# A change to a kernel

A Trainium2 kernel in raw Bass. Each change is traced through the code before it is run; then its result is given, and at the end why.

## The inputs

From the reference program:

~~~python
kernel_name = 'mk_xattn_seq_d1_seqx_r2_9f31bb'
~~~

The reference program's inputs, by name, type and shape:

~~~text
x: float32 [16, 512, 512]
ctx_1024: float32 [16, 512, 512]
L0_xattn_wq: float32 [512, 512]
L0_xattn_wk: float32 [512, 512]
L0_xattn_wv: float32 [512, 512]
L0_xattn_bq: float32 [512]
L0_xattn_bk: float32 [512]
L0_xattn_bv: float32 [512]
L0_xattn_wo: float32 [512, 512]
L0_xattn_bo: float32 [512]
L0_xattn_ln1_g: float32 [512]
L0_xattn_ln1_b: float32 [512]
L0_xattn_ln2_g: float32 [512]
L0_xattn_ln2_b: float32 [512]
L0_xattn_w1: float32 [512, 2048]
L0_xattn_b1: float32 [2048]
L0_xattn_w2: float32 [2048, 512]
L0_xattn_b2: float32 [512]
~~~

## The kernel

This version passes the check below. Parts that the changes do not touch are left out, as marked.

~~~python
from contextlib import ExitStack
import concourse.bass as bass
from concourse import mybir
from concourse.alu_op_type import AluOpType as ALU
ACT = mybir.ActivationFunctionType
F32 = mybir.dt.float32
F32R = mybir.dt.float32r
BF16 = mybir.dt.bfloat16
P = 128
EPS = 1e-5
MASKED = 3.0e38
# ... lines 12 to 48 stand in the diff
            for job, at in jobs:
                if job == "R" and first and g == 0 or job == "B" and not first or job[0] == "O" and first:
                    continue
                if last and (job[0] == "X" or job in ("Q0", "K0", "V0a")):
                    continue
                done = 0
                for k, n in at.items():
                    steps[TG * g + k].append((job, done, done + n))
                    done += n
# ... lines 58 to 60 left out
    with ExitStack() as ctx:
        def sb(name, shape, dt=F32):
            return ctx.enter_context(nc.sbuf_tensor(name, shape, dt))
        def pb(name):
            return ctx.enter_context(nc.psum_tensor(name, [P, 512], F32))
        def sem(name):
            return ctx.enter_context(nc.semaphore(name))
# ... lines 68 to 70 left out
        bqs = sb("bqs", [P, NG])
        bo_row = sb("bo_row", [P, D])
        xt = sb("xt", [P, QT, D])
        xnT_hi = sb("xnT_hi", [P, KT, S], F32R)
        xnT_lo = sb("xnT_lo", [P, KT, S], F32R)
        c_raw = sb("c_raw", [P, 2, S])
        cT_hi = sb("cT_hi", [P, KT, S], F32R)
        cT_lo = sb("cT_lo", [P, KT, S], F32R)
        st_hi = sb("st_hi", [P, 2, S], F32R)
# ... lines 80 to 108 stand in the diff
        raw_in = [sem(f"raw_in{i}") for i in range(4)]
# ... lines 110 to 124 stand in the diff
        bn_ok, mv_ok, ve_ok, rstd_ok, xn_ok, c_hi_ok, c_done, res_ok = (
            sem(n) for n in ("bn_ok", "mv_ok", "ve_ok", "rstd_ok", "xn_ok", "c_hi_ok", "c_done", "res_ok"))
        def jobs_of(steps):
            order, ends = [], {}
            for n, slot in enumerate(steps):
                for job, first, _ in slot:
                    if first == 0:
                        order.append((job, n // TG))
                    ends[job, n // TG] = n
            return order, ends
        class Iteration:
# ... lines 136 to 143 left out
            def bank(self, job, g):
                return (self.start + self.place(job, g)) % BANKS_D
            def done(self, job, g):
                return self.b * self.per_batch + (self.start + self.place(job, g) + 1)
            def bank_wait(self, job, g):
                return self.b * (self.per_batch // BANKS_D) + ((self.start + self.place(job, g)) // BANKS_D + 1)
            def bank_read(self, job, g):
                return self.b * (self.per_batch // BANKS_D) + ((self.start + self.place(job, g)) // BANKS_D + 2)
# ... lines 152 to 155 left out
        pro = Iteration(0, 0, [[(job, 0, COUNT[job[0]])] for job in PRO], first=True)
# ... lines 157 to 172 left out
        def _(sp):
            def one(view, b):
                return view[bass.ds(b, 1)].rearrange("o p t d -> p (o t) d")
            def load_c(m, fb):
                sp.dma_start(c_raw[:, fb % 2, :], one(c_v, m)[:, fb, :]).then_inc(c_in[fb % 2], 16)
            def stack_parts(it, w, job, g, par, G):
                def copy(part, src):
                    sp.dma_start(stack[32 * part:32 * part + 32, par, w, :, :].bitcast(F32),
                                 src[:, w, :].bitcast(F32)).then_inc(stacked, 16)
                sp.wait_ge(qk_hi, G * 2 + (w + 1))
                for part in ((0, 1), (0, 2))[w]:
                    copy(part, st_hi)
                sp.wait_ge(d_free[it.bank(job, g)], it.bank_read(job, g))
                copy(2 - w, st_lo)
            sp.sem_inc(stored, 16)
            sp.dma_start(vec[:], vecs).then_inc(vec_in, 16)
            sp.dma_start(xt[:], one(x_v, 0)).then_inc(x_in, 16)
# ... lines 190 to 197 left out
            sp.dma_start(bo_row[:], bo.partition_broadcast(P)).then_inc(bo_in, 16)
# ... lines 199 to 201 left out
            load_c(0, 3)
            sp.wait_ge(scaled, KT)
            sp.wait_ge(bias_mm, 1)
            load_weight(3)
            for w, job in enumerate(("Q0", "K0")):
# ... lines 207 to 221 stand in the diff
                b = it.b
                if it.tail:
                    for t in range(QT):
                        store(it, t)
                    return
                if not it.last:
                    sp.wait_ge(c_done, b * 4 + 4)
                    load_c(b + 1, 0)
                    load_c(b + 1, 1)
# ... lines 231 to 237 stand in the diff
                else:
                    sp.wait_ge(stored, b * 64 + 16)
                if not it.last:
                    sp.dma_start(xt[:], one(x_v, b + 1)).then_inc(x_in, 16)
                stacks(it, 2)
                if not it.last:
# ... lines 244 to 247 left out
                    sp.wait_ge(dense, it.done("X3", 2))
                sp.dma_start(xt[:], one(x_v, b)).then_inc(res_in, 16)
# ... lines 250 to 252 left out
            sp.wait_ge(stored, 64 * B + 16)
        @block.tensor
        def _(pe):
# ... lines 256 to 259 left out
            def dense_step(it, job, g, i, j):
                kind, bank = job[0], bank_d[it.bank(job, g)]
                if i == 0:
                    pe.wait_ge(d_free[it.bank(job, g)], it.bank_wait(job, g))
                if kind == "X":
                    t, m = int(job[1]), (0 if it is pro else it.b + 1)
                    pe.wait_ge(xn_ok, m * QT + (t + 1))
                    for f in range(KT):
                        mm = pe.transpose(bank[:, P * f:P * f + P], xt[:, t, P * f:P * f + P], ident[:])
                elif kind == "B":
                    pe.wait_ge(bvx_ok, 1)
                    pe.wait_ge(raw_in[3], 16)
                    for kt in range(KT):
# ... lines 273 to 282 stand in the diff
                        pe.wait_ge(wo_lo_done, 1)
                    if i == 0 and job == "O0":
                        pe.wait_ge(oT_done, it.b * NG + 1)
                    if i == 0 and job == "Q0":
                        for m in range(QT - BANKS_D, QT):
                            x, xg = f"X{m}", 0 if it is pro else 2
                            pe.wait_ge(d_free[it.bank(x, xg)], it.bank_read(x, xg))
                    for n in range(i, j):
                        tile, at = divmod(n, 12)
                        kt, part = divmod(at, 3)
                        if job == "K0" and part == 0:
                            pe.wait_ge(c_done, (0 if it is pro else it.b * 4 + 4) + (kt + 1))
                        cols, out = slice(P * t, P * t + P), bank[:]
                        if kind == "Q":
                            left, right, rows = w_of[0], xnT, slice(0, S)
                        elif kind == "K":
                            left, right, rows = w_of[1], cT, slice(0, S)
                        elif kind == "V":
                            left, right = cT, w_of[2]
                            cols = slice(P * (2 * t + tile), P * (2 * t + tile) + P)
                            rows = slice(HALF * "ab".index(job[2]), HALF * "ab".index(job[2]) + HALF)
# ... lines 304 to 317 stand in the diff
                off = 0
                for qt in qts:
                    w = P * (qt + 1)
                    mm = pe.matmul(bank_s[n % BANKS_S][:, off:off + w], stack[0:96, g % 2, 0, r, P * qt:P * qt + P],
# ... lines 322 to 363 stand in the diff
                        for kt in range(KT):
# ... lines 365 to 404 stand in the diff
            def layer_norm_stats(m, t):
                if t == 0:
                    dve.wait_ge(x_in, m * 16 + 16)
                V.bn_stats(stats[:, t, :], xt[:, t, :]).then_inc(bn_ok, 1)
                if t < QT - 1:
                    return
                for t in range(QT):
                    dve.wait_ge(bn_ok, m * QT + (t + 1))
                    dve.sem_inc(carriers, 1)
                    V.bn_aggr(mv[:, t, :], stats[:, t, :]).then_inc(mv_ok, 1)
                dve.wait_ge(mv_ok, m * QT + QT)
                V.tensor_scalar(ve[:], mv[:, :, 1], EPS, None, ALU.add).then_inc(ve_ok, 1)
            def normalise(m, t):
                if t == 0:
                    dve.wait_ge(rstd_ok, m + 1)
                V.tensor_scalar(xt[:, t, :], xt[:, t, :], mv[:, t, 0:1], rstd[:, t:t + 1],
                                ALU.subtract, ALU.mult).then_inc(xn_ok, 1)
            def x_low(it, job, g, m):
                t = int(job[1])
                dve.wait_ge(x_hi, m * QT + (t + 1))
                cols = slice(P * t, P * t + P)
                V.tensor_tensor(xnT_lo[:, :, cols], bank_d[it.bank(job, g)][:].rearrange("p (f c) -> p f c", f=KT),
                                xnT_hi[:, :, cols].bitcast(F32), ALU.subtract).then_inc(d_free[it.bank(job, g)], 1)
            def qk_low(it, job, g, G):
                w, hg, bank = "QK".index(job[0]), int(job[1]), it.bank(job, g)
                dve.wait_ge(qk_hi, G * 2 + (w + 1))
# ... lines 431 to 479 stand in the diff
            V.tensor_scalar(bqs[:], bqs[:], -SCALE, None, ALU.mult).then_inc(scaled, 1)
            weight_low(1, w_lo_done)
            dve.wait_ge(scaled, KT + 1)
            qk_low(pro, "Q0", 0, 0)
            weight_low(2, w_lo_done)
            qk_low(pro, "K0", 0, 0)
            weight_low(3, wo_lo_done)
            dve.wait_ge(consts, 2)
# ... lines 488 to 504 stand in the diff
                        for t in range(QT):
                            if k == STATS_AT[t]:
                                layer_norm_stats(it.b + 1, t)
                        for t in range(QT):
                            if k == NORMALISE_AT[t]:
                                normalise(it.b + 1, t)
                    for job, jg in it.ended(n - 1):
                        if job[0] in "QK":
                            qk_low(it, job, jg, it.b * NG + (jg + 1))
                    for job, jg in it.ended(n):
                        if job == "B":
                            dve.wait_ge(dense, it.done(job, jg))
                            dve.wait_ge(bo_in, 16)
                            V.tensor_tensor(bo_row[:], bank_d[it.bank(job, jg)][:], bo_row[:],
                                            ALU.add).then_inc(d_free[it.bank(job, jg)], 1)
                        if job[0] == "O":
                            t, bank = int(job[1]), it.bank(job, jg)
                            dve.wait_ge(dense, it.done(job, jg))
                            dve.wait_ge(res_ok, it.b * QT + (t + 1 - QT))
                            V.tensor_tensor(xt[:, t, :], bank_d[bank][:], xt[:, t, :],
                                            ALU.add).then_inc(d_free[bank], 1)
            over_batches(dve, body)
        @block.scalar
        def _(act):
            A = nc.scalar
            def x_high(it, job, g):
                t = int(job[1])
                act.wait_ge(dense, it.done(job, g))
                A.copy(xnT_hi[:, :, P * t:P * t + P],
                       bank_d[it.bank(job, g)][:].rearrange("p (f c) -> p f c", f=KT)).then_inc(x_hi, 1)
            def qk_high(it, job, g, G):
                w, hg, bank = "QK".index(job[0]), int(job[1]), it.bank(job, g)
                act.wait_ge(dense, it.done(job, g))
                if it is not pro:
                    act.wait_ge(stacked, G * 96)
                bias = bqs[:, hg:hg + 1] if w == 0 else vec[:, 3, hg:hg + 1]
                A.activation(st_hi[:, w, :], bank_d[bank][:], ACT.Identity, bias=bias,
                             scale=1.0).then_inc(qk_hi, 1)
            def v_copy(it, job, g):
                t, half, bank = int(job[1]), "ab".index(job[2]), it.bank(job, g)
# ... lines 545 to 570 stand in the diff
                    act.wait_ge(dense, it.done("O3", 1))
                A.copy(oT_hi[:, g % NG, :], rT[:]).then_inc(oT_hi_ok, 1)
# ... lines 573 to 582 stand in the diff
            weight_high(2)
# ... lines 584 to 604 stand in the diff
                        if job[0] == "V":
                            v_copy(it, job, jg)
            over_batches(act, body)
        @block.gpsimd
        def _(pool):
            G_ = nc.gpsimd
            def context(m, fb):
# ... lines 612 to 629 stand in the diff
                                 op=ALU.subtract).then_inc(oT_done, 1)
            pool.sem_inc(oT_done, 1)
# ... lines 632 to 671 stand in the diff
    F = w1.shape[1]
    KT = D // P
    QT = S // P
    C = S // 2
    assert D == S and F == 4 * D and KT == 4
# ... lines 677 to 680 left out
    ADDS = [(0, "C11"), (0, "C12"), (0, "C22"), (1, "C11"), (1, "C12"), (1, "C22")]
# ... lines 682 to 694 left out
    with ExitStack() as ctx:
        def sb(name, shape, dt=F32):
            return ctx.enter_context(nc.sbuf_tensor(name, shape, dt))
        def pb(name):
            return ctx.enter_context(nc.psum_tensor(name, [P, 512], F32))
        def sem(name):
            return ctx.enter_context(nc.semaphore(name))
# ... lines 702 to 709 left out
        sums = sb("s_sums", [P, 4, C])
# ... lines 711 to 717 left out
        ident = sb("identb", [P, P])
# ... lines 719 to 726 left out
        bank_t = pb("bank_t")
        def x_bank(f):
            return [bank_t, bank_z2, bank_y2, bank_t][f]
        carriers = sem("carriersb")
        vec_in, b2_in = sem("vecb_in"), sem("b2_in")
        raw_in = [sem(f"rawb_in{i}") for i in range(4)]
        xn_in, xr_in, b_in, b_stored, stored = (sem(n) for n in ("xn_in", "xr_in", "b_in", "b_stored", "out_stored"))
        ready, consts = sem("readyb"), sem("constsb")
# ... lines 735 to 757 left out
        def g_block(d, name):
            rows, cols = "C1 C2".split().index(name[:2]), "12".index(name[2])
# ... lines 760 to 781 left out
        def _(sp):
# ... lines 783 to 809 left out
            def body(c, ph, first, last, ahead=False):
# ... lines 811 to 843 left out
                to = x_v if ph == 0 else out_v
# ... lines 845 to 859 left out
        def _(pe):
            def x_transpose(m, f, bank):
                if f == 0:
                    pe.wait_ge(xn_ok, m * QT + QT)
                for t in range(QT):
                    mm = pe.transpose(bank[:, P * t:P * t + P], xn[:, t, P * f:P * f + P], ident[:])
# ... lines 866 to 872 left out
            def layer1(c, ph, first, d, at_place):
# ... lines 874 to 897 left out
                for m in range(2):
                    cols = slice(P * (2 * d + m), P * (2 * d + m) + P)
                    for kt in range(2):
                        mm = block_product(bank[:, C * m:C * m + C], w1_hi[:, at_place, kt, cols],
# ... lines 902 to 904 left out
            def layer2(c, ph, first, k):
# ... lines 906 to 923 left out
                for h in range(2):
# ... lines 925 to 927 left out
                    for kt in (2 * h, 2 * h + 1):
                        for t in range(2):
                            rows = slice(P * t, P * t + P)
                            mm = block_product(bank[:, C * t:C * t + C], a_hi[:, k % 2, kt, rows],
# ... lines 932 to 959 left out
        def _(dve):
            V = nc.vector
# ... lines 962 to 973 left out
            def normalise(m, t):
                if t == 0:
                    dve.wait_ge(rstd_ok, m + 1)
                V.tensor_scalar(xn[:, t, :], xn[:, t, :], mv[:, t, 0:1], rstd[:, t:t + 1],
                                ALU.subtract, ALU.mult).then_inc(xn_ok, 1)
            def low(out_, value, high, sem_):
                V.tensor_tensor(out_, value, high.bitcast(F32), ALU.subtract).then_inc(sem_, 1)
            def w1_parts(u, part, stage):
                q = w1_quarters(raw1[u])
                cols = slice(C * part, C * part + C)
# ... lines 984 to 1042 left out
            def add(c, d, name):
                place, bank, copy = {"C11": (2, bank_z, "P1"), "C12": (4, bank_y, "U2"), "C22": (5, bank_x[d], "P5")}[name]
# ... lines 1045 to 1215 left out
            def x_high(m, f, bank):
                act.wait_ge(x_t, m * KT + (f + 1))
                A.activation(hT[:, f, :], bank[:], ACT.Identity, bias=vec[:, KT + f:KT + f + 1],
                             scale=vec[:, f:f + 1]).then_inc(hT_ok, 1)
# ... lines 1220 to 1247 left out
            def copy(c, d, name):
                place, bank, to = {"P1": (0, bank_x[d], "C11"), "P5": (1, bank_y, "C22"), "U2": (3, bank_x[d], "C12")}[name]
                act.wait_ge(step1, at(c, STEPS, (d, place)))
                A.copy(g_block(d, to), bank[:].rearrange("p (m s) -> p m s", m=2)).then_inc(copied, 1)
# ... lines 1252 to 1372 left out
            def inverse_root(m):
                pool.wait_ge(ve_ok, m + 1)
                G_.tensor_tensor(out=rstd[:], in0=ve[:], in1=nhalf[:], op=ALU.pow).then_inc(rstd_ok, 1)
# ... lines 1376 to 1394 left out
    D = x.shape[-1]
# ... lines 1396 to 1422 left out
~~~

## The check

Each version is built for the chip and then run in the instruction-level simulator with its race detector on. The run must end, and the outputs must be finite and agree with the reference within bounds. A version can fail by a data race, a semaphore race, a deadlock, NaN or inf, wrong values, a read of memory that it has not written, or a refusal by the build. The simulator fills memory that was never written with NaN and refuses most reads of bytes that still belong to an earlier tile. The race detector takes semaphore waits and drains, with what follows from them, as order. Queue order serves between TensorE's matmuls and transposes, except in the row-tile case below; on another engine it does not order a compute instruction's write after an earlier compute instruction's read, whatever the distance. It also counts as data races, when nothing orders them, two engines on one PSUM bank and 32-partition quadrant, reads included; two matmuls from different row tiles of one tiling mode into one bank and quadrant; and two Pool instructions in which different Q7 cores both read or both write the same 16 partitions, the cores being counted from each operand's start partition. A wait on an engine's compute instruction covers its earlier compute instructions. Most reads of SBUF or PSUM bytes last written under another tensor's name are refused, padding included.

## Change 1, to the kernel above

~~~diff
--- before.py
+++ after.py
@@ -12,37 +12,41 @@
 HEADS = 16
 BANKS_S = 2
 BANKS_D = 3
-SLOTS_S = 4
-LAG = 3
-POS = [0, 1, 3, 2]
-def tile_of(k):
-    if k < 4:
-        return 0, k, (0, 1)
-    return 1, (k - 4) // 2, (2 + (k - 4) % 2,)
-ACT_MOVES = (5, 9, 11)
-def act_moves(k):
-    return k in ACT_MOVES
+SLOTS_S = 2
+BANKS_P = 2
+SCORES = [(r, qts) for p in (0, 2) for r, qts in
+          ((p, (0, 1)), (p + 1, (0, 1)), (p, (2,)), (p, (3,)), (p + 1, (2,)), (p + 1, (3,)))]
+MINIMA_AT = (7, 12)
+PROBS_AT = ((9, 10, 11), (14, 15, 16))
+PROBS = [(0, (0,)), (1, (0,)), (0, (1,)), (1, (1,)), (0, (2, 3)), (1, (2, 3))]
+KEY_AT = (0, 512, 896, 1152)
+MASKS = 4
+ADDS = 3
 def stage_a(nc, x, ctxT, wq, wk, wv, wo, vecs, bo, x1):
     B, S, D = x.shape
     HD = D // HEADS
     KT = D // P
     QT = S // P
     NG = HEADS // 4
-    TG = 12
-    TB = NG * TG
+    TG = 20
+    SG = len(SCORES)
+    TB = NG * SG
+    PG = 2 * (1 + len(PROBS))
     SCALE = float(HD) ** -0.5
     HALF = D // 2
-    COUNT = {"X": 4, "Q": 12, "K": 12, "V": 24, "R": 4, "O": 12, "B": 4}
+    COUNT = {"X": 4, "Q": 12, "K": 12, "V": 24, "R": 8, "O": 12, "B": 4}
     PRO = ["X0", "X1", "X2", "X3", "Q0", "K0", "V0a"]
+    Q_AT, K_AT = {0: 4, 1: 4, 2: 4}, {3: 4, 4: 4, 5: 4}
     BESIDE = [
-        [("B", {0: 4}), ("Q1", {0: 6, 1: 6}), ("K1", {2: 6, 3: 6}), ("R", {5: 4}), ("V1a", {6: 8, 7: 8, 8: 8}), ("O0", {10: 6, 11: 6})],
-        [("Q2", {0: 6, 1: 6}), ("K2", {2: 6, 3: 6}), ("R", {4: 4}), ("O1", {5: 12}), ("O2", {7: 12}), ("O3", {8: 6, 9: 6}), ("V0b", {10: 12, 11: 12})],
-        [("Q3", {0: 6, 1: 6}), ("K3", {2: 6, 3: 6}), ("R", {4: 4}), ("V1b", {5: 12, 6: 12}), ("X0", {7: 4}), ("X1", {8: 4}), ("X2", {9: 4}), ("X3", {10: 4})],
-        [("Q0", {0: 6, 1: 6}), ("K0", {2: 6, 3: 6}), ("R", {4: 4}), ("V0a", {6: 8, 7: 4, 8: 4, 9: 4, 10: 4})],
+        [("B", {0: 4}), ("Q1", Q_AT), ("K1", K_AT), ("R", {8: 8}), ("V1a", {9: 6, 10: 6, 11: 6, 12: 6}), ("O0", {14: 6, 15: 6}), ("O1", {16: 6, 17: 6})],
+        [("Q2", Q_AT), ("K2", K_AT), ("O2", {6: 6, 7: 6}), ("R", {8: 8}), ("V0b", {9: 6, 10: 6, 11: 6, 12: 6}), ("O3", {13: 6, 14: 6})],
+        [("Q3", Q_AT), ("K3", K_AT), ("V1b", {6: 8, 7: 8, 8: 8}), ("R", {8: 8}), ("X0", {15: 4}), ("X1", {16: 4}), ("X2", {17: 4}), ("X3", {18: 4})],
+        [("Q0", Q_AT), ("K0", K_AT), ("R", {8: 8}), ("V0a", {9: 6, 10: 6, 11: 6, 12: 6})],
     ]
-    TAIL = [("R", {5: 4}), ("O0", {8: 12}), ("O1", {9: 12}), ("O2", {10: 12}), ("O3", {11: 12})]
-    R_AT, PV1_AT, PV0_AT, O_PROD_AT, O_HIGH_AT, O_HIGH_LATE = 4, 5, 9, 6, 7, 10
-    STATS_AT, NORMALISE_AT = (1, 3, 4, 4), (5, 6, 6, 7)
+    TAIL = [("R", {8: 8}), ("O0", {14: 12}), ("O1", {15: 12}), ("O2", {16: 12}), ("O3", {17: 12})]
+    PV_AT, RECIP_AT, O_PROD_AT, O_HIGH_AT, O_HIGH_LATE = 6, 9, 10, 11, 16
+    STATS_AT, NORMALISE_AT = (8, 9, 10, 11), (13, 13, 14, 14)
+    CONTEXT_AT = ((2, 9), (3, 1))
     def beside(groups, first, last):
         steps = [[] for _ in range(TG * len(groups))]
         for g, jobs in enumerate(groups):
@@ -80,29 +84,27 @@
         st_lo = sb("st_lo", [P, 2, S], F32R)
         stack = sb("stack", [P, 2, 2, 4, S], F32R)
         v_sb = sb("v_sb", [P, QT, D])
-        sm = sb("sm", [P, SLOTS_S, 512])
-        pT = sb("pT", [P, 4, 1280])
+        prob = sb("prob", [P, 4 * 1280 + 4 * 384])
+        junk = sb("junk", [P, SLOTS_S, 512], BF16)
         rT = sb("rT", [P, 512])
         oT_hi = sb("oT_hi", [P, NG, S], F32R)
         oT_lo = sb("oT_lo", [P, NG, S], F32R)
         mask = sb("mask", [P, 512], BF16)
         ident = sb("ident", [P, P])
-        mins = sb("mins", [P, 2, 16])
-        sums = sb("sums", [P, 2, 16])
-        recips = sb("recips", [P, 2, 16])
+        ones = sb("ones", [P, HD])
+        mins = sb("mins", [P, 2, QT, 4])
         stats = sb("stats", [P, QT, 6])
         mv = sb("mv", [P, QT, 2])
         ve = sb("ve", [P, QT])
         rstd = sb("rstd", [P, QT])
         nhalf = sb("nhalf", [P, QT])
-        pT_flat = pT[:].rearrange("p a b -> p (a b)")
-        raw = [pT_flat[:, 0:KT * D], pT_flat[:, KT * D:2 * KT * D], sm[:].rearrange("p t n -> p (t n)"),
-               pT_flat[:, 0:KT * D]]
-        assert SLOTS_S * 512 == KT * D
+        pT = prob[:, 0:4 * 1280].rearrange("p (r c) -> p r c", r=4)
+        pre = prob[:, 4 * 1280:].rearrange("p (r c) -> p r c", r=4)
+        raw = [prob[:, KT * D * i:KT * D * i + KT * D] for i in (0, 1, 2, 0)]
         wq_scaled = v_sb[:].rearrange("p t n -> p (t n)")
         bvx = rT[:].rearrange("p (t m) -> p t m", t=KT)
         bank_s = [pb(f"bank_s{i}") for i in range(BANKS_S)]
-        bank_t = [pb(f"bank_t{i}") for i in range(2)]
+        bank_p = [pb(f"bank_p{i}") for i in range(BANKS_P)]
         bank_v = pb("bank_v")
         bank_d = [pb(f"bank_d{i}") for i in range(BANKS_D)]
         vec_in, bo_in = sem("vec_in"), sem("bo_in")
@@ -110,15 +112,13 @@
         x_in, res_in, stored = sem("x_in"), sem("res_in"), sem("stored")
         c_in = [sem(f"c_in{i}") for i in range(2)]
         stacked = sem("stacked")
-        carriers = sem("carriers")
+        carriers, chosen = sem("carriers"), sem("chosen")
         ready = sem("ready")
         consts, bias_mm, scaled, w_hi_done, w_lo_done, wo_lo_done, bvx_ok, bias_ok = (
             sem(n) for n in ("consts", "bias_mm", "scaled", "w_hi_done", "w_lo_done", "wo_lo_done", "bvx_ok", "bias_ok"))
-        scored, masked, probs, transposed, pv_done = (
-            sem(n) for n in ("scored", "masked", "probs", "transposed", "pv_done"))
-        moved = [sem(f"moved{i}") for i in range(2)]
-        recip_ok, rexp_ok, o_prod, oT_hi_ok, oT_done = (
-            sem(n) for n in ("recip_ok", "rexp_ok", "o_prod", "oT_hi_ok", "oT_done"))
+        scored, masked, scored_t, scored_t_read, probs, pre_ok, pv_done = (
+            sem(n) for n in ("scored", "masked", "scored_t", "scored_t_read", "probs", "pre_ok", "pv_done"))
+        o_prod, oT_hi_ok, oT_done = (sem(n) for n in ("o_prod", "oT_hi_ok", "oT_done"))
         dense = sem("dense")
         d_free = [sem(f"d_free{i}") for i in range(BANKS_D)]
         qk_hi, x_hi = sem("qk_hi"), sem("x_hi")
@@ -207,15 +207,15 @@
                 stack_parts(pro, w, job, 0, 0, 0)
             def stacks(it, g):
                 if g > 0:
-                    sp.wait_ge(scored, it.b * TB + TG * g)
+                    sp.wait_ge(scored_t, it.b * (NG * PG) + PG * g)
                     sp.sem_inc(carriers, 1)
                 elif not it.first:
-                    sp.wait_ge(scored, it.b * TB)
+                    sp.wait_ge(scored_t, it.b * (NG * PG))
                     sp.sem_inc(carriers, 1)
                 for w, name in enumerate("QK"):
                     stack_parts(it, w, f"{name}{(g + 1) % NG}", g, (g + 1) % 2, it.b * NG + (g + 1))
             def store(it, t):
-                g = 0 if it.tail or t == 0 else 1
+                g = 0 if it.tail or t < 2 else 1
                 sp.wait_ge(d_free[it.bank(f"O{t}", g)], it.bank_read(f"O{t}", g))
                 sp.dma_start(one(x1_v, it.b - 1)[:, t, :], xt[:, t, :]).then_inc(stored, 16)
             def body(it):
@@ -231,7 +231,7 @@
                 for g in range(2):
                     stacks(it, g)
                     if not it.first:
-                        for t in ((0,), (1, 2, 3))[g]:
+                        for t in ((0, 1), (2, 3))[g]:
                             store(it, t)
                 if it.first:
                     sp.wait_ge(dense, pro.done("X3", 0))
@@ -273,10 +273,11 @@
                         mm = pe.matmul(bank[:], bvx[:, kt, :], raw[3][:, D * kt:D * kt + D],
                                        start=(kt == 0), stop=(kt == KT - 1))
                 elif kind == "R":
-                    pe.wait_ge(rexp_ok, it.b * NG + g)
-                    for c in range(QT):
-                        mm = pe.transpose(bank[:, P * c:P * c + P],
-                                          rT[:, P * c:P * c + P], ident[:])
+                    pe.wait_ge(pre_ok, 2 * ADDS * (it.b * NG + g))
+                    for cols, src in ((slice(0, P), pT[:, :, 0:P]), (slice(P, 512), pre[:, :, :])):
+                        for h in range(4):
+                            mm = pe.matmul(bank[32 * h:32 * h + 32, cols], ones[:], src[:, h, :],
+                                           start=True, stop=True, skip_group_check=True)
                 else:
                     t = int(job[1])
                     if i == 0 and job == "O0" and not it.tail:
@@ -304,14 +305,14 @@
                             out = bank[:, HALF * tile:HALF * tile + HALF]
                         else:
                             left, right, rows = oT, w_of[3], slice(0, D)
-                            cols = slice(P * POS[t], P * POS[t] + P)
+                            cols = slice(P * t, P * t + P)
                         mm = pe.matmul(out, left[part // 2][:, kt, cols], right[part % 2][:, kt, rows],
                                        start=(at == 0), stop=(at == 11))
                 if j == COUNT[kind]:
                     mm.then_inc(dense, 1)
-            def score(it, n):
-                g, k = divmod(n, TG)
-                _, r, qts = tile_of(k)
+            def score(it, g, k):
+                n = SG * g + k
+                r, qts = SCORES[k]
                 if k == 0:
                     pe.wait_ge(stacked, it.b * (96 * NG) + 96 * (g + 1))
                 pe.wait_ge(masked, it.b * TB + (n + 1))
@@ -322,42 +323,45 @@
                                    stack[0:96, g % 2, 1, r, 0:w], start=True, stop=True)
                     off += w
                 mm.then_inc(scored, 1)
-            def p_transpose(it, n):
-                k = n % TG
-                _, r, qts = tile_of(k)
-                pe.wait_ge(probs, it.b * TB + (n + 1))
-                pe.wait_ge(moved[n % 2], it.b * (TB // 2) + (n // 2 + 1))
-                for c in range(sum(qt + 1 for qt in qts)):
-                    mm = pe.transpose(bank_t[n % 2][:, P * c:P * c + P], sm[:, n % SLOTS_S, P * c:P * c + P], ident[:])
-                mm.then_inc(transposed, 1)
-            def pv(it, g, pair):
-                last_tile = TG * g + (3 if pair == 0 else 11)
-                for i in range(2):
-                    pe.wait_ge(moved[i], it.b * (TB // 2) + ((last_tile + 1) // 2 + 1))
-                if pair == 0:
-                    pe.wait_ge(o_prod, it.b * NG + (g + 1))
+            def minima_rows(it, g, p):
+                n = PG * g + PG // 2 * p
+                pe.wait_ge(masked, it.b * TB + (SG * g + SG // 2 * (p + 1) + BANKS_S))
+                pe.wait_ge(scored_t_read, it.b * (NG * PG) + (n + 1))
+                for qt in range(QT):
+                    mm = pe.matmul(bank_p[n % BANKS_P][96:98, P * qt:P * qt + P], mins[:, g % 2, qt, 2 * p:2 * p + 2],
+                                   ident[:], start=True, stop=True, skip_group_check=True)
+                mm.then_inc(scored_t, 1)
+            def score_t(it, g, p, i):
+                n = PG * g + PG // 2 * p + 1 + i
+                pe.wait_ge(scored_t_read, it.b * (NG * PG) + (n + 1 + (i == 0)))
+                head, tiles = PROBS[i]
+                off = 0
+                for j in tiles:
+                    w = S - P * j
+                    mm = pe.matmul(bank_p[n % BANKS_P][:, off:off + w], stack[0:98, g % 2, 1, 2 * p + head, P * j:P * j + P],
+                                   stack[0:98, g % 2, 0, 2 * p + head, P * j:S], start=True, stop=True)
+                    off += w
+                mm.then_inc(scored_t, 1)
+            def pv(it, g):
+                pe.wait_ge(probs, 2 * MASKS * (it.b * NG + (g + 1)))
+                pe.wait_ge(o_prod, it.b * NG + (g + 1))
                 if g in (0, 2):
-                    name = f"V{pair}{'ab'[g // 2]}"
-                    at = {"V0a": -1, "V1a": 0, "V0b": 1, "V1b": 2}[name]
-                    pe.wait_ge(d_free[it.bank(name, at)], it.bank_read(name, at))
-                if pair == 0:
-                    parts = [(0, 0, 256, 0), (1, 256, 128, 128)]
-                else:
-                    parts = [(0, 384, 256, 256), (1, 640, 256, 256), (2, 896, 256, 256), (3, 1152, 128, 256)]
-                for j, at, w, to in parts:
+                    for name in (f"V0{'ab'[g // 2]}", f"V1{'ab'[g // 2]}"):
+                        at = {"V0a": -1, "V1a": 0, "V0b": 1, "V1b": 2}[name]
+                        pe.wait_ge(d_free[it.bank(name, at)], it.bank_read(name, at))
+                for j in range(QT):
+                    w = S - P * j
                     for r in range(4):
                         h = 4 * (g % NG) + r
-                        mm = pe.matmul(bank_v[32 * r:32 * r + 32, to:to + w], v_sb[:, j, HD * h:HD * h + HD],
-                                       pT[:, r, at:at + w], start=(j == 0), stop=(j == len(parts) - 1),
+                        mm = pe.matmul(bank_v[32 * r:32 * r + 32, P * j:S], v_sb[:, j, HD * h:HD * h + HD],
+                                       pT[:, r, KEY_AT[j]:KEY_AT[j] + w], start=(j == 0), stop=(j == QT - 1),
                                        skip_group_check=True)
                 mm.then_inc(pv_done, 1)
             w_of = list(zip(w_hi, w_lo))
             xnT, cT, oT = (xnT_hi, xnT_lo), (cT_hi, cT_lo), (oT_hi, oT_lo)
-            pe.sem_inc(transposed, SLOTS_S)
-            pe.sem_inc(pv_done, 2)
             pe.wait_ge(consts, 1)
             for job in PRO:
-                if job == "Q0":
+                if job == "X3":
                     pe.wait_ge(vec_in, 16)
                     pe.wait_ge(raw_in[0], 16)
                     for g in range(NG):
@@ -365,40 +369,32 @@
                             mm = pe.matmul(bank_s[0][:, g:g + 1], raw[0][:, D * kt + P * g:D * kt + P * g + P],
                                            vec[:, 1, kt:kt + 1], start=(kt == 0), stop=(kt == KT - 1))
                     mm.then_inc(bias_mm, 1)
+                if job == "Q0":
                     pe.wait_ge(w_lo_done, 1)
                 if job == "K0":
                     pe.wait_ge(w_lo_done, 2)
                 if job == "V0a":
                     pe.wait_ge(w_lo_done, 3)
                 dense_step(pro, job, 0, 0, COUNT[job[0]])
+            pe.wait_ge(chosen, 4)
             def body(it):
                 for n, steps in enumerate(it.steps):
                     g, k = divmod(n, TG)
-                    if not it.tail:
-                        score(it, n)
+                    if not it.tail and k < SG:
+                        score(it, g, k)
+                    for p in range(2):
+                        if not it.tail and k in PROBS_AT[p]:
+                            at = 2 * PROBS_AT[p].index(k)
+                            score_t(it, g, p, at)
+                            score_t(it, g, p, at + 1)
                     for job, i, j in steps:
                         dense_step(it, job, g, i, j)
-                    if k == PV1_AT and not (it.first and g == 0):
-                        pv(it, g - 1, 1)
-                    if k == PV0_AT and not it.tail:
-                        pv(it, g, 0)
-                    if n >= LAG and not it.tail or n < LAG and not it.first:
-                        p_transpose(it, n - LAG)
+                    for p in range(2):
+                        if not it.tail and k == MINIMA_AT[p]:
+                            minima_rows(it, g, p)
+                    if k == PV_AT and not (it.first and g == 0):
+                        pv(it, g - 1)
             over_batches(pe, body)
-        def move_tile(eng, copy, it, n):
-            g, k = divmod(n, TG)
-            pair, r, qts = tile_of(k)
-            eng.wait_ge(transposed, it.b * TB + (n + 1 + SLOTS_S))
-            eng.wait_ge(pv_done, it.b * (2 * NG) + (2 * g + pair + 1))
-            bank = bank_t[n % 2]
-            if pair == 0:
-                out, src = pT[:, r, 0:384], bank[:, 0:384]
-            else:
-                qt = qts[0]
-                first = 0 if qt == 3 else P
-                out = pT[:, r, 384:1280].rearrange("p (c q) -> p c q", q=P)[:, first // P::2, :]
-                src = bank[:, 0:P * (qt + 1)].rearrange("p (c q) -> p c q", q=P)
-            copy(out, src).then_inc(moved[n % 2], 1)
         @block.vector
         def _(dve):
             V = nc.vector
@@ -431,49 +427,52 @@
                 bias = bqs[:, hg:hg + 1] if w == 0 else vec[:, 3, hg:hg + 1]
                 V.scalar_tensor_tensor(st_lo[:, w, :], bank_d[bank][:], bias, st_hi[:, w, :].bitcast(F32),
                                        ALU.add, ALU.subtract).then_inc(d_free[bank], 1)
-            def mask_and_max(it, n):
-                g, k = divmod(n, TG)
-                _, r, qts = tile_of(k)
+            def mask_and_min(it, g, k):
+                n = SG * g + k
+                r, qts = SCORES[k]
                 dve.wait_ge(scored, it.b * TB + (n + 1))
-                dve.wait_ge(transposed, it.b * TB + (n + 1))
+                dve.wait_ge(masked, it.b * TB + (n + 1 + BANKS_S - SLOTS_S))
                 dve.sem_inc(carriers, 1)
                 off = 0
                 for qt in qts:
                     w = P * (qt + 1)
-                    c = 4 * POS[qt] + r
-                    op = V.tensor_tensor_reduce(sm[:, n % SLOTS_S, off:off + w], bank_s[n % BANKS_S][:, off:off + w],
+                    op = V.tensor_tensor_reduce(junk[:, n % SLOTS_S, off:off + w], bank_s[n % BANKS_S][:, off:off + w],
                                                 mask[:, 512 - w:512], 1.0, 0.0, ALU.add, ALU.min,
-                                                mins[:, g % 2, c:c + 1])
+                                                mins[:, g % 2, qt, r:r + 1])
                     off += w
                 op.then_inc(masked, 1)
+            def o_reciprocal(it, g):
+                bank = it.bank("R", g + 1)
+                dve.wait_ge(dense, it.done("R", g + 1))
+                dve.wait_ge(oT_done, it.b * NG + (g + 1))
+                V.reciprocal(rT[:], bank_d[bank][:]).then_inc(d_free[bank], 1)
             def o_product(it, g):
                 dve.wait_ge(d_free[it.bank("R", g + 1)], it.bank_read("R", g + 1))
-                dve.wait_ge(pv_done, it.b * (2 * NG) + (2 * g + 4))
+                dve.wait_ge(pv_done, it.b * NG + (g + 1))
                 V.tensor_tensor(rT[:], bank_v[:], rT[:], ALU.mult).then_inc(o_prod, 1)
             dve.sem_inc(masked, BANKS_S)
             dve.sem_inc(o_prod, 1)
-            for i in range(2):
-                dve.sem_inc(moved[i], 1)
             for i in range(BANKS_D):
                 dve.sem_inc(d_free[i], 1)
             dve.wait_ge(vec_in, 16)
             V.tensor_copy(bvx, vec[:, 4, :].unsqueeze(2).to_broadcast([P, KT, P])).then_inc(bvx_ok, 1)
             for t in range(QT):
                 layer_norm_stats(0, t)
+            for t in range(QT):
+                normalise(0, t)
             dve.wait_ge(raw_in[0], 16)
             for kt in range(KT):
                 V.tensor_scalar(wq_scaled[:, D * kt:D * kt + D], raw[0][:, D * kt:D * kt + D],
                                 vec[:, 0, kt:kt + 1], -SCALE, ALU.mult, ALU.mult).then_inc(scaled, 1)
-            for t in range(QT):
-                normalise(0, t)
             def weight_low(i, done):
                 dve.wait_ge(w_hi_done, i + 1)
                 V.tensor_tensor(w_lo[i][:].rearrange("p t n -> p (t n)"), raw[i] if i else wq_scaled,
                                 w_hi[i][:].rearrange("p t n -> p (t n)").bitcast(F32),
                                 ALU.subtract).then_inc(done, 1)
+            for t in range(QT - 1):
+                x_low(pro, f"X{t}", 0, 0)
             weight_low(0, w_lo_done)
-            for t in range(QT):
-                x_low(pro, f"X{t}", 0, 0)
+            x_low(pro, f"X{QT - 1}", 0, 0)
             dve.wait_ge(bias_mm, 1)
             V.tensor_tensor(bqs[:], bank_s[0][:, 0:NG], vec[:, 2, :], ALU.add).then_inc(bias_ok, 1)
             dve.wait_ge(bias_ok, 1)
@@ -488,17 +487,14 @@
             def body(it):
                 for n in range(len(it.steps) + it.tail):
                     g, k = divmod(n, TG)
-                    if not it.tail:
-                        mask_and_max(it, n)
+                    if not it.tail and k < SG:
+                        mask_and_min(it, g, k)
                     for job, jg in it.ended(n):
                         if job[0] == "X":
                             x_low(it, job, jg, it.b + 1)
-                    if (n > LAG and not it.tail or n <= LAG and not it.first) and not act_moves((n - LAG - 1) % TG):
-                        move_tile(dve, V.tensor_copy, it, n - LAG - 1)
                     beside_previous = g < NG and not (it.first and g == 0) and n < len(it.steps)
-                    if k == 1 and beside_previous:
-                        dve.wait_ge(probs, it.b * TB + TG * g)
-                        V.reciprocal(recips[:, (g - 1) % 2, :], sums[:, (g - 1) % 2, :]).then_inc(recip_ok, 1)
+                    if k == RECIP_AT and beside_previous:
+                        o_reciprocal(it, g - 1)
                     if k == O_PROD_AT and beside_previous:
                         o_product(it, g - 1)
                     if not it.last and not it.tail and g == 2:
@@ -545,26 +541,33 @@
                 act.wait_ge(dense, it.done(job, g))
                 ahead = 1 if g == NG - 1 else 0
                 if not (it.first and not ahead):
-                    act.wait_ge(pv_done, it.b * (2 * NG) + (2 * NG * (ahead - 1) + 4 * half + 6))
+                    act.wait_ge(pv_done, it.b * NG + (NG * (ahead - 1) + 2 * half + 2))
                 A.copy(v_sb[:, 2 * t:2 * t + 2, HALF * half:HALF * half + HALF],
                        bank_d[bank][:].rearrange("p (t c) -> p t c", t=2)).then_inc(d_free[bank], 1)
-            def exponential(it, n):
-                g, k = divmod(n, TG)
-                _, r, qts = tile_of(k)
-                act.wait_ge(masked, it.b * TB + (n + 1 + BANKS_S))
-                off = 0
-                for qt in qts:
-                    w = P * (qt + 1)
-                    c = 4 * POS[qt] + r
-                    row = sm[:, n % SLOTS_S, off:off + w]
-                    op = A.activation(row, row, ACT.Exp, bias=mins[:, g % 2, c:c + 1], scale=-1.0,
-                                      accum_out=sums[:, g % 2, c:c + 1])
-                    off += w
-                op.then_inc(probs, 1)
-            def r_copy(it, g):
-                bank = it.bank("R", g + 1)
-                act.wait_ge(dense, it.done("R", g + 1))
-                A.copy(rT[:], bank_d[bank][:]).then_inc(d_free[bank], 1)
+            def minima_out(it, g, p):
+                n = PG * g + PG // 2 * p
+                act.wait_ge(scored_t, it.b * (NG * PG) + (n + 1))
+                A.activation(stack[96:98, g % 2, 0, 2 * p:2 * p + 2, :],
+                             bank_p[n % BANKS_P][96:98, :].unsqueeze(1).to_broadcast([2, 2, S]),
+                             ACT.Identity, scale=-1.0).then_inc(scored_t_read, 1)
+            def exponential(it, g, p, i):
+                n = PG * g + PG // 2 * p + 1 + i
+                if p == 0 and i == 0:
+                    if it.first and g == 0:
+                        act.wait_ge(wo_lo_done, 1)
+                        act.wait_ge(dense, it.done("B", 0))
+                    else:
+                        act.wait_ge(dense, it.done("R", g))
+                act.wait_ge(scored_t, it.b * (NG * PG) + (n + 1))
+                head, tiles = PROBS[i]
+                w = sum(S - P * j for j in tiles)
+                A.activation(pT[:, 2 * p + head, KEY_AT[tiles[0]]:KEY_AT[tiles[0]] + w], bank_p[n % BANKS_P][:, 0:w],
+                             ACT.Exp, scale=-1.0).then_inc(scored_t_read, 1)
+            def context_high(it, m, fb):
+                act.wait_ge(c_in[fb % 2], m * 32 + 16 * (fb // 2 + 1))
+                if fb == 0:
+                    act.wait_ge(dense, it.done("V1b", 2))
+                A.copy(cT_hi[:, fb, :], c_raw[:, fb % 2, :]).then_inc(c_hi_ok, 1)
             def o_high(it, g):
                 act.wait_ge(o_prod, it.b * NG + (g + 2))
                 if g == 0 and not it.first:
@@ -573,10 +576,12 @@
             def weight_high(i):
                 act.wait_ge(raw_in[i], 16)
                 A.copy(w_hi[i][:].rearrange("p t n -> p (t n)"), raw[i] if i else wq_scaled).then_inc(w_hi_done, 1)
+            act.sem_inc(scored_t_read, BANKS_P)
             act.wait_ge(scaled, KT)
+            for t in range(QT - 1):
+                x_high(pro, f"X{t}", 0)
             weight_high(0)
-            for t in range(QT):
-                x_high(pro, f"X{t}", 0)
+            x_high(pro, f"X{QT - 1}", 0)
             weight_high(1)
             act.wait_ge(scaled, KT + 1)
             qk_high(pro, "Q0", 0, 0)
@@ -584,21 +589,32 @@
             qk_high(pro, "K0", 0, 0)
             weight_high(3)
             v_copy(pro, "V0a", 0)
+            act.wait_ge(consts, 1)
+            for par in range(2):
+                for p in range(2):
+                    A.copy(stack[96:98, par, 1, 2 * p:2 * p + 2, :],
+                           ident[96:98, 96:98].unsqueeze(2).to_broadcast([2, 2, S])).then_inc(chosen, 1)
             def body(it):
                 for n in range(len(it.steps)):
                     g, k = divmod(n, TG)
                     for job, jg in it.ended(n):
                         if job[0] == "X":
                             x_high(it, job, jg)
-                    if not it.tail:
-                        exponential(it, n)
-                    if (n > LAG and not it.tail or n <= LAG and not it.first) and act_moves((n - LAG - 1) % TG):
-                        move_tile(act, A.copy, it, n - LAG - 1)
+                    for p in range(2):
+                        if not it.tail and k == MINIMA_AT[p]:
+                            minima_out(it, g, p)
+                        if not it.tail and k in PROBS_AT[p]:
+                            at = 2 * PROBS_AT[p].index(k)
+                            exponential(it, g, p, at)
+                            exponential(it, g, p, at + 1)
                     if not (it.first and g == 0):
-                        if k == R_AT:
-                            r_copy(it, g - 1)
                         if k == (O_HIGH_LATE if g == 1 else O_HIGH_AT):
                             o_high(it, g - 1)
+                    if not it.last and not it.tail:
+                        for half, at in enumerate(CONTEXT_AT):
+                            if (g, k) == at:
+                                for fb in (2 * half, 2 * half + 1):
+                                    context_high(it, it.b + 1, fb)
                     for job, jg in it.ended(n):
                         if job[0] in "QK":
                             qk_high(it, job, jg, it.b * NG + (jg + 1))
@@ -612,18 +628,44 @@
                 pool.wait_ge(c_in[fb % 2], m * 32 + 16 * (fb // 2 + 1))
                 pool.sem_inc(carriers, 1)
                 G_.tensor_copy(cT_hi[:, fb, :], c_raw[:, fb % 2, :]).then_inc(c_hi_ok, 1)
+                context_low(m, fb)
+            def context_low(m, fb):
                 pool.wait_ge(c_hi_ok, m * 4 + (fb + 1))
                 G_.tensor_tensor(out=cT_lo[:, fb, :], in0=c_raw[:, fb % 2, :], in1=cT_hi[:, fb, :].bitcast(F32),
                                  op=ALU.subtract).then_inc(c_done, 1)
             def inverse_root(m):
                 pool.wait_ge(ve_ok, m + 1)
                 G_.tensor_tensor(out=rstd[:], in0=ve[:], in1=nhalf[:], op=ALU.pow).then_inc(rstd_ok, 1)
-            def expand(it, g):
-                pool.wait_ge(recip_ok, it.b * NG + (g + 1))
-                pool.wait_ge(oT_done, it.b * NG + (g + 1))
+            def mask_probs(it, g, p):
+                n = PG * g + PG // 2 * p + 1
+                for j in range(QT):
+                    last = max(i for i, (_, tiles) in enumerate(PROBS) if j in tiles)
+                    pool.wait_ge(scored_t_read, it.b * (NG * PG) + (n + last + 1 + BANKS_P))
+                    pool.sem_inc(carriers, 1)
+                    diagonal = pT[:, 2 * p:2 * p + 2, KEY_AT[j]:KEY_AT[j] + P]
+                    G_.affine_select(out=diagonal, in_=diagonal, compare_op=ALU.is_ge, fill=0.0, base=0,
+                                     pattern=[[0, 2], [1, P]], channel_multiplier=-1).then_inc(probs, 1)
+            def add_keys(it, g, p):
+                G = it.b * NG + g
+                if p == 0 and not (it.first and g == 0):
+                    pool.wait_ge(dense, it.done("R", g))
+                    pool.sem_inc(carriers, 1)
+                pool.wait_ge(probs, MASKS * (2 * G + (p + 1)))
                 pool.sem_inc(carriers, 1)
-                G_.tensor_copy(rT[:].rearrange("p (c r d) -> p c r d", c=4, r=4), recips[:, g % 2, :].rearrange("p (c r) -> p c r", c=4).unsqueeze(3)
-                               .to_broadcast([P, 4, 4, HD])).then_inc(rexp_ok, 1)
+                heads = slice(2 * p, 2 * p + 2)
+                G_.tensor_tensor(out=pre[:, heads, :], in0=pT[:, heads, P:S], in1=pT[:, heads, 512:896],
+                                 op=ALU.add).then_inc(pre_ok, 1)
+                for i, j in ((1, 2), (2, 3)):
+                    cols = slice(P * i, 384)
+                    pool.wait_ge(pre_ok, ADDS * (2 * G + p) + i)
+                    pool.sem_inc(carriers, 1)
+                    G_.tensor_tensor(out=pre[:, heads, cols], in0=pre[:, heads, cols],
+                                     in1=pT[:, heads, KEY_AT[j]:KEY_AT[j] + S - P * j], op=ALU.add).then_inc(pre_ok, 1)
+            def residual(b):
+                pool.wait_ge(res_in, b * 16 + 16)
+                for t in range(QT):
+                    G_.tensor_tensor(out=xt[:, t, :], in0=xt[:, t, :], in1=bo_row[:],
+                                     op=ALU.add).then_inc(res_ok, 1)
             def o_low(it, g):
                 pool.wait_ge(oT_hi_ok, it.b * NG + (g + 1))
                 G_.tensor_tensor(out=oT_lo[:, g % NG, :], in0=rT[:], in1=oT_hi[:, g % NG, :].bitcast(F32),
@@ -632,40 +674,41 @@
             G_.memset(ident[:], 1.0).then_inc(ready, 1)
             G_.memset(mask[:], 0.0).then_inc(ready, 1)
             G_.memset(nhalf[:], -0.5).then_inc(ready, 1)
-            pool.wait_ge(ready, 3)
+            G_.memset(ones[:], 1.0).then_inc(ready, 1)
+            pool.wait_ge(ready, 4)
             G_.affine_select(out=ident[:], in_=ident[:], compare_op=ALU.is_equal, fill=0.0, base=0,
                              pattern=[[-1, P]], channel_multiplier=1).then_inc(consts, 1)
             G_.affine_select(out=mask[:, 384:512], in_=mask[:, 384:512], compare_op=ALU.is_ge, fill=MASKED, base=0,
                              pattern=[[-1, P]], channel_multiplier=1).then_inc(consts, 1)
-            for fb in range(2):
-                context(0, fb)
             inverse_root(0)
-            for fb in (2, 3):
+            for fb in range(KT):
                 context(0, fb)
             def body(it):
-                if not it.first:
-                    expand(it, -1)
-                    o_low(it, -1)
-                if it.tail:
-                    return
-                expand(it, 0)
-                o_low(it, 0)
-                expand(it, 1)
-                if not it.last:
-                    inverse_root(it.b + 1)
-                o_low(it, 1)
-                if not it.last:
-                    pool.wait_ge(dense, it.done("V1b", 2))
-                    for fb in range(KT):
-                        context(it.b + 1, fb)
-                expand(it, 2)
-                o_low(it, 2)
+                for g in range(1 if it.tail else NG):
+                    previous = not (it.first and g == 0)
+                    if previous:
+                        add_keys(it, g - 1, 1)
+                    if g == 0 and previous:
+                        residual(it.b - 1)
+                    if g == 3 and not it.last:
+                        context_low(it.b + 1, 2)
+                        context_low(it.b + 1, 3)
+                    if previous and g != 1:
+                        o_low(it, g - 1)
+                    if it.tail:
+                        return
+                    mask_probs(it, g, 0)
+                    if g == 2 and not it.last:
+                        inverse_root(it.b + 1)
+                    add_keys(it, g, 0)
+                    if g == 2 and not it.last:
+                        context_low(it.b + 1, 0)
+                        context_low(it.b + 1, 1)
+                    mask_probs(it, g, 1)
+                    if g == 1:
+                        o_low(it, 0)
                 if it.first:
                     pool.wait_ge(d_free[it.bank("B", 0)], it.bank_read("B", 0))
-                pool.wait_ge(res_in, it.b * 16 + 16)
-                for t in range(QT):
-                    G_.tensor_tensor(out=xt[:, t, :], in0=xt[:, t, :], in1=bo_row[:],
-                                     op=ALU.add).then_inc(res_ok, 1)
             over_batches(pool, body)
 def stage_b(nc, x1, b_scratch, w1, w2, vecs, b2, out):
     B, S, D = x1.shape
~~~

### Trace

1. Hunks in order.
- Constants: `SLOTS_S` 2, `BANKS_P` 2, tables `SCORES`/`PROBS`/`KEY_AT`, TG 12→20, SG 12, TB 48, PG 14, R count 8, new `BESIDE`.
- Buffers: `sm`, `sums`, `recips` go. `prob` (holding `pT`, `pre`, `raw`), bf16 `junk` and `ones` come. `bank_t` becomes `bank_p`.
- Semaphores: `chosen`, `scored_t`, `scored_t_read`, `pre_ok` come. `transposed`, `moved`, `recip_ok`, `rexp_ok` go.
- SP: `stacks` waits on `scored_t`; stores are (0,1) and (2,3).
- PE: R is ones-matmuls; `minima_rows`, `score_t` and one `pv` per group are new.
- DVE: output to `junk`, `o_reciprocal`, prologue reordered.
- ACT: `minima_out`, `exponential` from PSUM, `context_high`, chosen rows 96:98.
- Pool: `mask_probs`, `add_keys`, `residual` moved into the next iteration.

2. Space. Removed: 8192+20480+384 = 29056 bytes. Added: 26624+2048+128+128 = 28928 bytes. SBUF shrinks. PSUM: 2+2+1+3 = 8 banks. Both fit.

3. Job ring. Does a steady batch still divide by 3? 6+6+8+4 = 24 jobs, as before. The first has 4+4+8+4 = 20, plus 7 in the prologue. Jobs finish in listed order (Q 0-2, K 3-5, O2 6-7, R 8, V0b 9-12, O3 13-14), so `dense` numbering follows issue. It holds.

4. Mathematics. `bqs` carries -SCALE, so a bank holds -s and the minimum is -max. `minima_out` writes +max (scale -1) in rows 96:98 of the Q side. The K side has 1 for its own head from `ident[96:98, 96:98]` and 0 for the other. Bank = -s+max, and Exp with scale -1 gives exp(s-max). Rounding of max to F32R is common to numerator and denominator and cancels. K parts lo at 1 and Q lo at 2 give hi·hi, hi·lo and lo·hi. Correct.

5. Rows written before read? The rows `stack[96:98, par, 1, ...]` come from four copies, and `pe.wait_ge(chosen, 4)` precedes the body. Row pairs on the Q side come from `minima_out`. `score_t` with i=0 waits for `n + 2`; with initial `BANKS_P` 2 that demands n reads, the minima read n-1 included. SP writes only partitions 0 to 95. Closed.

6. Ring of `bank_p`. g=0, p=0: minima n=0, bank 0, wait 1. i=0: n=1, wait 3. i=1: n=2, bank 0, wait 3, so read 0 is done. i=2: n=3, wait 4, reads 0 and 1 done. p=1: n=7, bank 1, wait 8, six reads, so read 5 is done. Group 3 ends at n=55, and 56 per batch equals NG*PG. ACT follows the same order.

7. Is `stack` overwritten early? `stacks(it,1)` writes parity 0 after `scored_t` reaches 14, all of group 0. Group 0's `score` matmuls are earlier PE instructions, so they are covered. With g=0 and not first, the wait is 56·b. Closed.

8. `mask_and_min`: tile n waits for masked n+1 with 2 initial, so n-2 is complete and the junk slot is free. `mins[g%2]` is rewritten two groups later behind `scored`, after PE's minima matmul. The output is bf16 but the accumulator `mins` is fp32. Whether the builder objects to the bf16 main output is not printed. The mask 3e38 fits bf16.

9. Aliases in `prob`. raw[0..2] end at column 6144 of 6656. The first `exponential` waits `wo_lo_done` 1 and `dense` of B. The first covers `weight_low(3)` and, through `w_hi_done` 4, ACT's own reads. The second covers PE's read of raw[3]. Pool writes `pre` only after `scored_t_read`, hence after those. `bvx` in `rT` is read by B, long before the first reciprocal in group 1.

10. `pT` reuse. ACT in group g waits for R of group g at step 8. PE issues `pv(g-1)` at step 6, before it, and R itself waits for all six `pre_ok` of the previous group. Thus pv, R and Pool's additions are all done. Can R starve? Pool does `add_keys(g-1,1)` at the start of group g, needing exponentials of the previous group only. In group 1, `o_low(0)` comes after it, needing `o_high(0)` at ACT step 16, after O3 at PE step 14. No cycle.

11. Masking. Tile j is complete after PROBS index 1, 3, 5, 5. The wait `n + last + 1 + BANKS_P` counts exactly that read. The pattern gives q-k ≥ 0. The tile diagonals start at 0, 512, 896 and 1152, with widths 512, 384, 256 and 128 ending at 1280. Unmasked upper entries could overflow only with score gaps near 88, and the input scale is not printed.

12. Sums. Key tile 0 and tile 1 cover queries 128..511. Then `pre` columns 128:384 take tile 2, and 256:384 take tile 3. `pre_ok` 3 per pair gives 6 per group, as R waits. Heads 0,1 of `pre` are rewritten after R of the group; heads 2,3 come later on Pool, under the same wait. R's two column ranges use start without accumulation. The Trainium skill's PSUM page states that start clears bits and not data, so the first range survives.

13. `pv`: j=0 starts over all 512 columns, later j adds to P*j:S in the same quadrant, so the bits are set. `o_prod` has 1 initial and waits 4b+g+1: the preceding product. V copies: V0b waits 4b pvs (previous batch finished), V0a in group 3 waits 4b+2. Good.

14. `rT`: `o_reciprocal(g)` waits oT_done 4b+g+1 with 1 initial, so `o_low(g-1)` is complete and, through `oT_hi_ok`, ACT's read. `o_product` waits for the reciprocal's d_free. `oT_hi[0]` is rewritten only after O3. Good.

15. Context. ACT's fb=0 copy waits V1b, the last reader of `cT`. `c_in` chains back to `c_done`, hence to Pool's earlier read of `cT_hi`. Pool waits `c_hi_ok`. fb 2,3 at (3,1) need SP loads issued in lines left out; K0 steps 3-5 wait `c_done`. Group 2's Pool work for fb 0,1 needs exponentials of steps 9-11. No cycle in what is printed. `c_hi_ok` changes incrementer from Pool to ACT, but ACT's are behind V1b, itself behind `c_done`.

16. Residual and layer norm. `res_ok` reaches 4b in the next iteration before DVE's O additions. `bo_row` is covered by the wait at the first body's end. Stats at (2,8) wait `x_in`, loaded after stores 2,3 of group 1. `inverse_root` follows `mask_probs(2,0)`, and `normalise` is at 13. Reachable.

17. Prologue. X3 needs X0's bank, freed by `x_low` X0, placed ahead of `weight_low(0)`. ACT does X0-2, then weight 0, then X3. `inverse_root(0)` needs x, and `vec_in` ahead of it on DVE. `bank_s[0]` is read for `bqs` before `scaled` 5, which ACT awaits before `chosen`. Fine.

18. Operands. The minima matmul writes 96:98, a legal column start; ACT reads and writes start at 96. Pool touches SBUF only. `activation` without a bias relies on a default that is not printed.

19. Weighing: no printed line gives a fault. The riskiest access is ACT's overwrite of `pT`, closed by `act.wait_ge(dense, it.done("R", g))`. Left over are the bf16 junk output and unmasked exponentials. The forecast is a pass.

Verdict before the run: it passes the check (chance of passing: 80 in 100).

### Result

The version passed the check. It also gave the right result on a Trainium2 chip.

## Why change 1 passed

A near version failed with a data race:

~~~text
RaceCondition: Serialization hazard (Pool instruction with Q7 core 6 reading SBUF partitions 96-111 then Pool instruction with Q7 core 0 reading SBUF partitions 96-111): the earlier instruction is Pool instruction #20 and engine Pool is only synchronized with Pool instructions through #19 when the current instruction issues; two Q7 cores both reading, or both writing, the same 16 SBUF partitions at the same time can corrupt data and hang the Pool engine (seen on trn2 hardware). Make the Pool engine wait for the earlier instruction's completion before it issues the current one.
Earlier instruction:
[cut]
~~~

From that version to this one:

~~~diff
--- before.py
+++ after.py
@@ -590,4 +590,9 @@
             weight_high(3)
             v_copy(pro, "V0a", 0)
+            act.wait_ge(consts, 1)
+            for par in range(2):
+                for p in range(2):
+                    A.copy(stack[96:98, par, 1, 2 * p:2 * p + 2, :],
+                           ident[96:98, 96:98].unsqueeze(2).to_broadcast([2, 2, S])).then_inc(chosen, 1)
             def body(it):
                 for n in range(len(it.steps)):
@@ -679,9 +684,4 @@
             for fb in range(KT):
                 context(0, fb)
-            pool.wait_ge(consts, 2)
-            for par in range(2):
-                for p in range(2):
-                    G_.tensor_copy(stack[96:98, par, 1, 2 * p:2 * p + 2, :],
-                                   ident[96:98, 96:98].unsqueeze(2).to_broadcast([2, 2, S])).then_inc(chosen, 1)
             def body(it):
                 for g in range(1 if it.tail else NG):
~~~

The place that could most easily have broken is the filling of `stack[96:98, par, 1, ...]`, a small operand that starts at partition 96. The message gives the deciding rule, and the settled core mapping agrees: Q7 cores are counted from the operand's start partition, and two cores may not both read, or both write, the same 16 partitions without a completion wait or an explicit drain between the two Pool instructions.

The near version ran these copies as `G_.tensor_copy` on Pool, reading `ident[96:98, 96:98]`, so core 0 read partitions 96-111. An earlier Pool instruction starting at partition 0 had core 6 read the same partitions. The message cuts off its name. It is likely one of the last context instructions, since `pool.wait_ge(consts, 2)` covers the setup selects but not the `context(0, fb)` work after them.

In the passing version ACT makes the copies with `A.copy`, and the compute instructions printed on Pool in this stage all start at partition 0. Core k then always has the same partitions, so the pairing cannot arise. `act.wait_ge(consts, 1)` orders the copies after `ident` is built, and `pe.wait_ge(chosen, 4)` orders the matmul reads after all four copies.

The Trainium skill's GPSIMD page also says consecutive Pool instructions are no barrier between cores. The passing version gave the right result on a chip.

The trace in hindsight. The forecast was right. Steps 5 to 7 and 9 to 14 carried it: the recounted waits for `bank_p`, `stack`, `pT`, `pre`, `rT` and `oT_hi` hold. Step 5 closed the order from `chosen` to the matmul reads, but not why the copies belong on ACT. Step 18 checked only that Pool touches SBUF and never compared the start partitions of Pool operands, so the near version's risk stayed unexamined.

The pass settles that the bf16 `junk` output and the `activation` without a bias build, and that unmasked exponentials do no harm on the tested inputs. Step 15 rested partly on left-out SP loads; steps 8 and 18 left builder behaviour open.

To carry over. When a change adds a small operand starting above partition 0, check which engine runs it. On Pool, count the Q7 cores from that start and look for a completion wait or an explicit drain against earlier Pool instructions that touch the same 16 partitions.
